# A change to a kernel

A Trainium2 kernel in raw Bass. Each change is traced through the code before it is run; then its result is given, and at the end why.

## The inputs

From the reference program:

~~~python
kernel_name = 'mk_adaln_attn_ffn_d1_seqx_r8_0e911f'
~~~

The reference program's inputs, by name, type and shape:

~~~text
x: float32 [32, 32, 128]
itok_B_0_15: int32 [32]
itok_B_0_2: int32 [32]
L0_cond_weights: float32 [16, 128, 128]
L0_cond_b: float32 [16, 128]
L0_attn_time_decay: float32 [128]
L0_attn_time_first: float32 [128]
L0_attn_time_mix_key: float32 [1, 1, 128]
L0_attn_time_mix_value: float32 [1, 1, 128]
L0_attn_time_mix_receptance: float32 [1, 1, 128]
L0_attn_w_key: float32 [128, 128]
L0_attn_w_value: float32 [128, 128]
L0_attn_w_receptance: float32 [128, 128]
L0_attn_w_output: float32 [128, 128]
L0_attn_rms_key: float32 [128]
L0_attn_rms_value: float32 [128]
L0_attn_rms_receptance: float32 [128]
L0_attn_rms_output: float32 [128]
L0_cond2_W1: float32 [128, 32]
L0_cond2_b1: float32 [32]
L0_cond2_v: float32 [32]
L0_ffn_shared_gate: float32 [128, 352]
L0_ffn_shared_up: float32 [128, 352]
L0_ffn_shared_down: float32 [352, 128]
L0_ffn_routed_gate: float32 [7, 128, 352]
L0_ffn_routed_up: float32 [7, 128, 352]
L0_ffn_routed_down: float32 [7, 352, 128]
L0_ffn_Wr: float32 [128, 7]
L0_ffn_routing_bias: float32 [7]
~~~

## The kernel

This version passes the check below. Parts that the changes do not touch are left out, as marked.

~~~python
from contextlib import ExitStack
import concourse.bass as bass
from concourse import mybir
ALU = mybir.AluOpType
ACT = mybir.ActivationFunctionType
AX_X = mybir.AxisListType.X
F32 = mybir.dt.float32
F32R = mybir.dt.float32r
BF16 = mybir.dt.bfloat16
I32 = mybir.dt.int32
P = 128
B, T, D = 32, 32, 128
SUBJECTS = 16
GATHER = {"vector": (0, 7), "scalar": (7, 13), "gpsimd": (13, 16)}
TILES = B * T // P
HALVES = 2
HB = B // HALVES
HT = TILES // HALVES
N = HB * T
TP = T + 1
HID = 352
CH = [(0, 128), (128, 128), (256, HID - 256)]
NCH = len(CH)
E_ROUTED = 7
E_ALL = E_ROUTED + 1
A_DIM = 32
GU = 2 * HID
PACK = GU + NCH * D
ROUND = 12582912.0
RMS_EPS = 1e-8
TINY = 1e-5
WIDE = 128
BIG = 1e30
COL = {n: i for i, n in enumerate(
    ["decay", "first", "mix_k", "mix_v", "mix_r", "rms_k", "rms_v", "rms_r", "rms_o"])}
def adaln_attention_ffn(nc, x, x_t, subject, prompt_type, cond, cols, attn_w, w1, b1_v,
                        router_w, router_b, experts, out):
    ctx = ExitStack()
    with ctx:
        def sb(name, shape, dt=F32):
            return ctx.enter_context(nc.sbuf_tensor(name, shape, dt))
        def sem(name):
            return ctx.enter_context(nc.semaphore(name))
# ... lines 44 to 48 left out
        vec = sb("vec", [P, len(COL)])
# ... lines 50 to 76 left out
        scan_w = sb("scan_w", [P, HB, TP])
# ... lines 78 to 86 left out
        mixed = sb("mixed", [P, HALVES, 3, N])
        square = sb("square", [P, HALVES, 3, N])
        weighted = sb("weighted", [P, HALVES, 3, N])
        scaled = mixed
        quant = sb("quant", [P, HALVES, 3, N], BF16)
        stat = sb("stat", [P, HALVES, 8, 3 * HT])
        back = square
        k_pad = sb("k_pad", [P, HALVES, HB, TP])
        val, rec, exp_r = (shifted[:, :, m, :] for m in range(3))
        eps = sb("eps", [P, HALVES, HB, TP])
        dec_arg, new_arg = weighted[:, :, 1, :], weighted[:, :, 2, :]
        dec_pad = sb("dec_pad", [P, HALVES, HB, TP])
        new_pad = sb("new_pad", [P, HALVES, HB, TP])
        newv_pad = sb("newv_pad", [P, HALVES, HB, TP])
        alpha = sb("alpha", [P, HALVES, HB, TP])
        beta = sb("beta", [P, HALVES, HB, TP])
        tau, arg = mixed[:, :, 0, :], mixed[:, :, 1:3, :]
        e12 = sb("e12", [P, HALVES, 2, N])
        prod = cond_w[:].rearrange("p b d -> p (b d)")[:, 0:HALVES * 4 * N].rearrange(
            "p (h k n) -> p h k n", h=HALVES, k=4)
        mixed_o = weighted[:, :, 2, :]
# ... lines 108 to 133 left out
        ps = [ctx.enter_context(nc.psum_tensor(f"ps{i}", [P, 512], F32)) for i in range(8)]
        gate_ps, up_ps, bc_ps, acc_ps = ps[0:2], ps[2:4], ps[4:6], ps[6:8]
        def tiles(ap):
            return ap.rearrange("p (n c) -> p n c", n=HT)
        def steps(ap):
            return ap.rearrange("p (b t) -> p b t", t=T)
        def lane(ap, n):
            return ap.broadcast_to([P, n])
        names = """in_subj in_xt in_vec in_aw in_small in_x in_type in_cond stored
            const_ready zero_ready ident_ready one_less_done decay_done log_w_ready scan_ready abs_ready
            tot_ready w_q_ready back_ready penalty_ready count_ready ptype_ready
            h_ps h_ready shift_ready mix_ready square_ready weighted_ready weighted_t sumsq_ready
            meansq_ready rms_ready scale_ready scale_bc quant_ready proj_ready back_bc back_sb
            k_ready r_ready exp_r_ready dec_arg_ready new_arg_ready dec_ready new_ready
            arg_ready e12_ready o_ready sq_o wo_ready wo_t sumsq_o meansq_o rms_o scale_o
            bc_o quant_o out_ps x2_ready x2_t_ps x2_t_ready w1_ps tanh_ready score_ps
            soft_arg exp_s blocks_ready pooled_ps y_ready y_hi_ready y_split logit_ps
# ... lines 151 to 156 left out
        def gather(name, engine, eng, copy, between=lambda: None):
            first, end = GATHER[name]
            eng.wait_ge(s["in_subj"], 16)
            who = [nc.values_load_multi_w_load_instructions(
                subj[0:1, half * HB + first:half * HB + end], engines=[engine], min_val=0,
                max_val=SUBJECTS - 1, skip_runtime_bounds_check_because=table)[1]
                for half in range(HALVES)]
            eng.wait_ge(s["in_cond"], 16)
            for half in range(HALVES):
                if half:
                    between()
                for k in range(end - first):
                    b = half * HB + first + k
                    copy(cond_w[:, b:b + 1, :], cond_all[:, bass.ds(who[half][k], 1), :]
                         ).then_inc(gathered[name], 1)
# ... lines 172 to 205 left out
        def _(pool):
            step = [0]
            def then(ins):
                step[0] += 1
                ins.then_inc(s["pool_step"], 1)
                pool.wait_ge(s["pool_step"], step[0])
# ... lines 212 to 243 left out
            def term(dst, kind, rows):
                then(pool.tensor_tensor(dst[:], is_kind[:, kind, :].unsqueeze(2).broadcast_to(shape),
                                        rows[:].unsqueeze(1).broadcast_to(shape), ALU.mult))
# ... lines 247 to 251 left out
            pool.tensor_scalar(penalty[:], mask[:], BIG, -BIG, ALU.mult, ALU.add
                               ).then_inc(s["penalty_ready"], 1)
            for half in range(HALVES):
                pool.wait_ge(s["meansq_ready"], half + 1)
                pool.tensor_tensor(stat[:, half, 1, :], stat[:, half, 0, :], neg_half[:], ALU.pow
                                   ).then_inc(s["rms_ready"], 1)
            for half in range(HALVES):
                pool.wait_ge(s["meansq_o"], half + 1)
                pool.tensor_tensor(stat[:, half, 1, 0:HT], stat[:, half, 0, 0:HT], neg_half[:, 0:HT],
                                   ALU.pow).then_inc(s["rms_o"], 1)
            def split(e, pair, b):
                w = raw[:, b, :]
                pool.wait_ge(expert_in[b], (pair + 1) * 16)
                pool.tensor_tensor(w_hi[b][:], w, zero_col[:].broadcast_to([P, PACK]), ALU.add).then_inc(s["pool_in"], 1)
                pool.wait_ge(s["pool_in"], e + 1)
                pool.tensor_tensor(w_lo[b][:], w, w_hi[b][:].bitcast(F32), ALU.subtract
                                   ).then_inc(s["weight_split"], 1)
# ... lines 269 to 275 left out
        def _(act):
# ... lines 277 to 281 left out
            def per_half(f):
                for half in range(HALVES):
                    f(half)
            def shift(half):
                act.wait_ge(s["h_ready"], half + 1)
                act.wait_ge(s["one_less_done"], 1)
                for m in range(3):
                    act.activation(steps(shifted[:, half, m, :]), h_pad[:, half, :, 0:T], ACT.Identity,
                                   scale=one_less[:, m:m + 1]).then_inc(s["shift_ready"], 1)
            def squares(half):
                for m in range(3):
                    act.wait_ge(s["mix_ready"], 3 * half + m + 1)
                    act.activation(square[:, half, m, :], mixed[:, half, m, :], ACT.Square
                                   ).then_inc(s["square_ready"], 1)
# ... lines 296 to 298 left out
            def backs(half):
                for m in range(3):
                    act.wait_ge(s["back_bc"], 3 * half + m + 1)
                    act.activation(back[:, half, m, :], ps[4 * half][:], ACT.Copy
                                   ).then_inc(s["back_sb"], 1)
            per_half(backs)
            def exps(half):
# ... lines 306 to 311 left out
                for j in range(2):
                    act.wait_ge(s["arg_ready"], 2 * half + j + 1)
                    act.activation(e12[:, half, j, :], arg[:, half, j, :], ACT.Exp
                                   ).then_inc(s["e12_ready"], 1)
                act.wait_ge(s["r_ready"], half + 1)
                act.activation(exp_r[:, half, :], rec[:, half, :], ACT.Exp, scale=-1.0
                               ).then_inc(s["exp_r_ready"], 1)
            per_half(exps)
            def square_o(half):
                act.wait_ge(s["o_ready"], half + 1)
                act.activation(square[:, half, 0, :], mixed_o[:, half, :], ACT.Square
                               ).then_inc(s["sq_o"], 1)
            per_half(square_o)
            def pool_in(half):
                act.wait_ge(s["x2_t_ps"], half + 1)
                act.activation(x2_t[:, half, :], ps[4 * half + 1][:], ACT.Copy
                               ).then_inc(s["x2_t_ready"], 1)
                act.wait_ge(s["w1_ps"], half + 1)
                act.wait_ge(s["in_small"], 64)
                act.activation(tanh_t[:, half, :], ps[4 * half + 2][0:A_DIM, :], ACT.Tanh,
                               bias=b1v[:, 0:1]).then_inc(s["tanh_ready"], 1)
            per_half(pool_in)
            def softmax(half):
                act.wait_ge(s["soft_arg"], half + 1)
                act.activation(soft[:, half], scores[:, half], ACT.Exp).then_inc(s["exp_s"], 1)
            per_half(softmax)
            def y_copy(half):
                act.wait_ge(s["pooled_ps"], half + 1)
                act.activation(y[:, half, :], ps[4 * half + 1][:], ACT.Copy).then_inc(s["y_ready"], 1)
                act.activation(y_hi[:, half, :], ps[4 * half + 1][:], ACT.Copy
                               ).then_inc(s["y_hi_ready"], 1)
# ... lines 343 to 346 left out
            def yw_high(n, b):
                act.wait_ge(s["yw_ready"], n + 1)
                act.activation(yw_hi[b][:], yw, ACT.Copy).then_inc(s["yw_hi_ready"], 1)
            def chunk(q, b, c):
                rows = CH[c][1]
                act.wait_ge(s["gu_ready"], q + 1)
                act.activation(silu[0:rows, b, :], gate_ps[b][0:rows, :], ACT.Silu
                               ).then_inc(s["silu_ready"], 1)
            def high(q, b, c):
                rows = CH[c][1]
                act.wait_ge(s["hid_ready"], q + 1)
                act.activation(hid_hi[c][0:rows, :], hid[0:rows, b, :], ACT.Copy
                               ).then_inc(s["hid_hi_ready"], 1)
# ... lines 360 to 382 left out
        def _(v):
            step = [0]
            def then(ins):
                step[0] += 1
                ins.then_inc(s["vec_step"], 1)
                v.wait_ge(s["vec_step"], step[0])
            def weight_sums():
                v.wait_ge(s["in_aw"], 16)
                v.tensor_reduce(abs_sum[:], aw[:], AX_X, ALU.add, apply_absolute_value=True
                                ).then_inc(s["abs_ready"], 1)
            gather("vector", mybir.EngineType.DVE, v, v.tensor_copy, weight_sums)
            v.wait_ge(s["in_vec"], 16)
            v.tensor_scalar(one_less[:], vec[:, 2:5], -1.0, 1.0, ALU.mult, ALU.add
                            ).then_inc(s["one_less_done"], 1)
            v.wait_ge(s["decay_done"], 1)
            v.tensor_scalar(log_w[:], decay[:], -1.0, None, ALU.mult).then_inc(s["log_w_ready"], 1)
            v.wait_ge(s["log_w_ready"], 1)
            v.wait_ge(s["const_ready"], 10)
# ... lines 401 to 413 left out
            def per_half(f):
                for half in range(HALVES):
                    f(half)
            def h_out(half):
                v.wait_ge(s["h_ps"], half + 1)
                v.tensor_tensor(h_pad[:, half, :, 1:TP], steps(ps[4 * half][:]),
                                cond_w[:, half * HB:(half + 1) * HB, D:D + 1].broadcast_to([P, HB, T]),
                                ALU.add).then_inc(s["h_ready"], 1)
            def mix(half):
                v.wait_ge(s["h_ready"], half + 1)
                for m in range(3):
                    v.wait_ge(s["shift_ready"], 3 * half + m + 1)
                    v.scalar_tensor_tensor(out=steps(mixed[:, half, m, :]), in0=h_pad[:, half, :, 1:TP],
                                           scalar=vec[:, 2 + m:3 + m], in1=steps(shifted[:, half, m, :]),
                                           op0=ALU.mult, op1=ALU.add).then_inc(s["mix_ready"], 1)
                for m in range(3):
                    v.wait_ge(s["mix_ready"], 3 * half + m + 1)
                    v.tensor_scalar(weighted[:, half, m, :], mixed[:, half, m, :], vec[:, 5 + m:6 + m],
                                    None, ALU.mult).then_inc(s["weighted_ready"], 1)
            for half in range(HALVES):
                h_out(half)
                mix(half)
            def row_sums(half, n, sumsq, meansq_sem, turned):
                v.wait_ge(sumsq[0], half + 1)
                v.tensor_scalar(stat[:, half, 0, 0:n], sumsq[1], 1.0 / D, RMS_EPS, ALU.mult, ALU.add
                                ).then_inc(meansq_sem, 1)
                for m in range(n // HT):
                    v.wait_ge(turned, n // HT * half + m + 1)
                    last = v.tensor_reduce(stat[:, half, 2, HT * m:HT * m + HT],
                                           tiles(ps[4 * half + 1 + m][:]), AX_X, ALU.max,
                                           apply_absolute_value=True)
                then(last)
            def scale_rows(half, n, rms_sem, back_w, done):
                st = stat[:, half]
                v.wait_ge(rms_sem, half + 1)
                then(v.tensor_tensor(st[:, 3, 0:n], st[:, 2, 0:n], st[:, 1, 0:n], ALU.mult))
                then(v.tensor_scalar(st[:, 4, 0:n], st[:, 3, 0:n], TINY, None, ALU.max))
                then(v.reciprocal(st[:, 5, 0:n], st[:, 4, 0:n]))
                v.scalar_tensor_tensor(out=st[:, 6, 0:n], in0=st[:, 1, 0:n], scalar=127.0,
                                       in1=st[:, 5, 0:n], op0=ALU.mult, op1=ALU.mult).then_inc(done, 1)
                v.tensor_tensor(st[:, 7, 0:n].rearrange("p (m n) -> p m n", n=HT),
                                st[:, 4, 0:n].rearrange("p (m n) -> p m n", n=HT), back_w,
                                ALU.mult).then_inc(done, 1)
# ... lines 457 to 461 left out
                scale_rows(half, 3 * HT, s["rms_ready"],
                           w_back[:, 0:3].unsqueeze(2).broadcast_to([P, 3, HT]), s["scale_ready"])
            def quantise(half):
                for m in range(3):
                    v.wait_ge(s["scale_bc"], 3 * half + m + 1)
                    v.wait_ge(s["weighted_ready"], 3 * half + m + 1)
                    then(v.tensor_tensor(scaled[:, half, m, :], weighted[:, half, m, :],
                                         ps[4 * half + 1 + m][:], ALU.mult))
                    v.tensor_scalar(quant[:, half, m, :], scaled[:, half, m, :], ROUND, -ROUND,
                                    ALU.add, ALU.add).then_inc(s["quant_ready"], 1)
            per_half(quantise)
            def wkv_args(half):
                v.wait_ge(s["proj_ready"], 3 * half + 1)
                v.wait_ge(s["back_sb"], 3 * half + 1)
                v.tensor_tensor(k_pad[:, half, :, 1:TP], steps(ps[4 * half + 1][:]),
                                steps(back[:, half, 0, :]), ALU.mult).then_inc(s["k_ready"], 1)
                v.wait_ge(s["k_ready"], half + 1)
                v.wait_ge(s["scan_ready"], 1)
                flat = "p b t -> p (b t)"
                then(v.tensor_tensor_scan(eps[:, half].rearrange(flat), scan_w[:].rearrange(flat),
                                          k_pad[:, half].rearrange(flat), 0.0, ALU.add, ALU.max))
                old, new, k = eps[:, half, :, 0:T], eps[:, half, :, 1:TP], k_pad[:, half, :, 1:TP]
                v.tensor_tensor(steps(dec_arg[:, half, :]), old, new, ALU.subtract
                                ).then_inc(s["dec_arg_ready"], 1)
                v.tensor_tensor(steps(new_arg[:, half, :]), k, new, ALU.subtract
                                ).then_inc(s["new_arg_ready"], 1)
                then(v.scalar_tensor_tensor(out=steps(tau[:, half, :]), in0=k, scalar=vec[:, 1:2],
                                            in1=old, op0=ALU.add, op1=ALU.max))
                v.tensor_tensor(steps(arg[:, half, 0, :]), old, steps(tau[:, half, :]), ALU.subtract
                                ).then_inc(s["arg_ready"], 1)
                v.scalar_tensor_tensor(out=steps(arg[:, half, 1, :]), in0=k, scalar=vec[:, 1:2],
                                       in1=steps(tau[:, half, :]), op0=ALU.add, op1=ALU.subtract
                                       ).then_inc(s["arg_ready"], 1)
                v.wait_ge(s["proj_ready"], 3 * half + 3)
                v.wait_ge(s["back_sb"], 3 * half + 3)
                v.tensor_tensor(rec[:, half, :], ps[4 * half + 3][:], back[:, half, 2, :], ALU.mult
                                ).then_inc(s["r_ready"], 1)
                then(v.tensor_tensor(val[:, half, :], ps[4 * half + 2][:], back[:, half, 1, :], ALU.mult))
            per_half(wkv_args)
            def wkv(half):
                flat = "p b t -> p (b t)"
                v.wait_ge(s["new_ready"], half + 1)
                v.wait_ge(s["dec_ready"], half + 1)
                then(v.tensor_tensor(newv_pad[:, half, :, 1:TP], new_pad[:, half, :, 1:TP],
                                     steps(val[:, half, :]), ALU.mult))
                v.tensor_tensor_scan(beta[:, half].rearrange(flat), dec_pad[:, half].rearrange(flat),
                                     new_pad[:, half].rearrange(flat), 0.0, ALU.mult, ALU.add)
                then(v.tensor_tensor_scan(alpha[:, half].rearrange(flat), dec_pad[:, half].rearrange(flat),
                                          newv_pad[:, half].rearrange(flat), 0.0, ALU.mult, ALU.add))
                v.wait_ge(s["e12_ready"], 2 * half + 2)
                pr = prod[:, half]
                e1, e2 = e12[:, half, 0, :], e12[:, half, 1, :]
                v.tensor_tensor(steps(pr[:, 0, :]), steps(e1), beta[:, half, :, 0:T], ALU.mult)
                v.tensor_tensor(steps(pr[:, 1, :]), steps(e1), alpha[:, half, :, 0:T], ALU.mult)
                then(v.tensor_tensor(pr[:, 2, :], e2, val[:, half, :], ALU.mult))
                then(v.tensor_tensor(pr[:, 0, :], pr[:, 0, :], e2, ALU.add))
                v.wait_ge(s["exp_r_ready"], half + 1)
                then(v.scalar_tensor_tensor(out=pr[:, 3, :], in0=exp_r[:, half, :], scalar=1.0,
                                            in1=pr[:, 0, :], op0=ALU.add, op1=ALU.mult))
                v.reciprocal(pr[:, 0, :], pr[:, 3, :])
                then(v.tensor_tensor(pr[:, 1, :], pr[:, 1, :], pr[:, 2, :], ALU.add))
                v.tensor_tensor(mixed_o[:, half, :], pr[:, 1, :], pr[:, 0, :], ALU.mult
                                ).then_inc(s["o_ready"], 1)
                v.wait_ge(s["o_ready"], half + 1)
                v.tensor_scalar(weighted[:, half, 0, :], mixed_o[:, half, :], vec[:, 8:9], None, ALU.mult
                                ).then_inc(s["wo_ready"], 1)
            per_half(wkv)
            def scales_o(half):
                row_sums(half, HT, (s["sumsq_o"], ps[4 * half][:, 0:HT]), s["meansq_o"], s["wo_t"])
                scale_rows(half, HT, s["rms_o"], w_back[:, 3:4].unsqueeze(2).broadcast_to([P, 1, HT]),
                           s["scale_o"])
            per_half(scales_o)
            def quantise_o(half):
                v.wait_ge(s["bc_o"], half + 1)
                then(v.tensor_tensor(scaled[:, half, 0, :], weighted[:, half, 0, :],
                                     ps[4 * half + 2][:], ALU.mult))
                v.tensor_scalar(quant[:, half, 0, :], scaled[:, half, 0, :], ROUND, -ROUND,
                                ALU.add, ALU.add).then_inc(s["quant_o"], 1)
            per_half(quantise_o)
            def residual(half):
                v.wait_ge(s["out_ps"], half + 1)
                v.wait_ge(s["in_x"], 16)
                for n in range(HT):
                    t = half * HT + n
                    last = v.scalar_tensor_tensor(out=x2[:, t, :], in0=ps[4 * half + 3][:, n * D:(n + 1) * D],
                                                  scalar=stat[:, half, 7, n:n + 1], in1=x_tok[:, t, :],
                                                  op0=ALU.mult, op1=ALU.add)
                last.then_inc(s["x2_ready"], 1)
            per_half(residual)
            v.wait_ge(s["penalty_ready"], 1)
            v.tensor_reduce(count[:], mask[:], AX_X, ALU.add).then_inc(s["count_ready"], 1)
            def soft_in(half):
                v.wait_ge(s["score_ps"], half + 1)
                for g in range(4):
                    r = slice(32 * g, 32 * g + 32)
                    last = v.tensor_tensor(scores[r, half], tiles(ps[4 * half][:])[r, :, 32 * g:32 * g + 32],
                                           penalty[r, half * HT:(half + 1) * HT, :], ALU.add)
                then(last)
                then(v.tensor_reduce(row[:, half, 0, :], scores[:, half], AX_X, ALU.max))
                v.tensor_tensor(scores[:, half], scores[:, half],
                                row[:, half, 0, :].unsqueeze(2).broadcast_to([P, HT, T]), ALU.subtract
                                ).then_inc(s["soft_arg"], 1)
            per_half(soft_in)
            def soft_out(half):
                v.wait_ge(s["exp_s"], half + 1)
                v.wait_ge(s["count_ready"], 1)
                then(v.tensor_reduce(row[:, half, 1, :], soft[:, half], AX_X, ALU.add))
                then(v.tensor_tensor(row[:, half, 2, :], row[:, half, 1, :],
                                     count[:, half * HT:(half + 1) * HT], ALU.mult))
                then(v.reciprocal(row[:, half, 3, :], row[:, half, 2, :]))
                then(v.tensor_tensor(soft_n[:, half], soft[:, half],
                                     row[:, half, 3, :].unsqueeze(2).broadcast_to([P, HT, T]), ALU.mult))
                for g in range(4):
                    r = slice(32 * g, 32 * g + 32)
                    last = v.transpose(blocks[r, half, :, 32 * g:32 * g + 32], soft_n[r, half])
                last.then_inc(s["blocks_ready"], 1)
            per_half(soft_out)
            def y_low(half):
                v.wait_ge(s["y_hi_ready"], half + 1)
                v.tensor_tensor(y_lo[:, half, :], y[:, half, :], y_hi[:, half, :].bitcast(F32),
                                ALU.subtract).then_inc(s["y_split"], 1)
            per_half(y_low)
            wide = [P, TILES, E_ROUTED]
            ge, gt = gate_e, gate_t
            def over(k):
                return gt[:, k, :].unsqueeze(2).broadcast_to(wide)
# ... lines 588 to 598 left out
            def largest(k, probs):
                then(v.tensor_reduce(gt[:, k, :], ge[:, probs], AX_X, ALU.max))
                then(v.tensor_tensor(ge[:, 4], ge[:, probs], over(k), ALU.is_equal))
                then(v.tensor_tensor(ge[:, 4], ge[:, 4], rk, ALU.mult))
                then(v.tensor_reduce(gt[:, 2 + k, :], ge[:, 4], AX_X, ALU.max))
                then(v.tensor_tensor(ge[:, 5 + 2 * k], rk, over(2 + k), ALU.is_equal))
# ... lines 605 to 613 left out
            def yw_product(n, b):
                v.wait_ge(s["bc_ready"], n - 1)
                v.wait_ge(s["yw_split"], n - 1)
                v.tensor_tensor(yw, y[:, b, :], bc_ps[b][:], ALU.mult).then_inc(s["yw_ready"], 1)
            def yw_low(n, b):
                v.wait_ge(s["yw_hi_ready"], n - 1)
                v.tensor_tensor(yw_lo[b][:], yw, yw_hi[b][:].bitcast(F32), ALU.subtract
                                ).then_inc(s["yw_split"], 1)
            def product(q, b, c):
                rows = CH[c][1]
                v.wait_ge(s["silu_ready"], q + 1)
                if not isinstance(q, int) or q > 1:
                    v.wait_ge(s["hid_split"], q - 1)
                v.tensor_tensor(hid[0:rows, b, :], silu[0:rows, b, :], up_ps[b][0:rows, :], ALU.mult
                                ).then_inc(s["hid_ready"], 1)
            def low(q, b, c):
                rows = CH[c][1]
                v.wait_ge(s["hid_hi_ready"], q + 1)
                v.tensor_tensor(hid_lo[c][0:rows, :], hid[0:rows, b, :],
                                hid_hi[c][0:rows, :].bitcast(F32), ALU.subtract
                                ).then_inc(s["hid_split"], 1)
            def column(e, half):
                v.tensor_copy(route_col[:, half, :].unsqueeze(2),
                              route[:, half * HT:(half + 1) * HT, bass.ds(e - 1, 1)]
                              ).then_inc(s["column_ready"], 1)
# ... lines 639 to 672 left out
        def _(pe):
            def per_half(f):
                for half in range(HALVES):
                    f(half)
            def spread(bank, column):
                for n in range(HT):
                    last = pe.transpose(bank[:, n * P:(n + 1) * P], lane(column(n), P), ident[:])
                return last
# ... lines 681 to 695 left out
            def sum_squares(bank, column, squares):
                for n in range(HT):
                    at = column + n
                    last = pe.matmul(bank[:, at:at + WIDE], squares[:, n * P:(n + 1) * P],
                                     ones[:, 0:WIDE], start=True, stop=True)
                return last
            def turn(half):
                for m in range(3):
                    pe.wait_ge(s["square_ready"], 3 * half + m + 1)
                    last = sum_squares(ps[4 * half], m * HT, square[:, half, m, :])
                    if m == 2:
                        last.then_inc(s["sumsq_ready"], 1)
                    pe.wait_ge(s["weighted_ready"], 3 * half + m + 1)
                    for n in range(HT):
                        last = pe.transpose(ps[4 * half + 1 + m][:, n * P:(n + 1) * P],
                                            weighted[:, half, m, n * P:(n + 1) * P], ident[:])
                    last.then_inc(s["weighted_t"], 1)
            per_half(turn)
            def scale_out(half):
                pe.wait_ge(s["scale_ready"], 2 * half + 2)
                for m in range(3):
                    spread(ps[4 * half + 1 + m],
                           lambda n: stat[:, half, 6, m * HT + n:m * HT + n + 1]
                           ).then_inc(s["scale_bc"], 1)
# ... lines 720 to 731 left out
            def turn_o(half):
                pe.wait_ge(s["wo_ready"], half + 1)
                for n in range(HT):
                    last = pe.transpose(ps[4 * half + 1][:, n * P:(n + 1) * P],
                                        weighted[:, half, 0, n * P:(n + 1) * P], ident[:])
                last.then_inc(s["wo_t"], 1)
                pe.wait_ge(s["sq_o"], half + 1)
                sum_squares(ps[4 * half], 0, square[:, half, 0, :]).then_inc(s["sumsq_o"], 1)
            per_half(turn_o)
            def scale_out_o(half):
                pe.wait_ge(s["scale_o"], 2 * half + 2)
                spread(ps[4 * half + 2], lambda n: stat[:, half, 6, n:n + 1]).then_inc(s["bc_o"], 1)
            per_half(scale_out_o)
            def project_o(half):
                pe.wait_ge(s["quant_o"], half + 1)
                for n in range(HT):
                    last = pe.matmul(ps[4 * half + 3][:, n * D:(n + 1) * D],
                                     quant[:, half, 0, n * P:(n + 1) * P], w_q[:, 3, :],
                                     start=True, stop=True)
                last.then_inc(s["out_ps"], 1)
            per_half(project_o)
            def x2_turn(half):
                pe.wait_ge(s["x2_ready"], half + 1)
                for n in range(HT):
                    last = pe.transpose(ps[4 * half + 1][:, n * P:(n + 1) * P], x2[:, half * HT + n, :],
                                        ident[:])
                last.then_inc(s["x2_t_ps"], 1)
            per_half(x2_turn)
            pe.wait_ge(s["in_small"], 64)
            def score(half):
                pe.wait_ge(s["x2_t_ready"], half + 1)
                pe.matmul(ps[4 * half + 2][0:A_DIM, :], w1_sb[:], x2_t[:, half, :], start=True, stop=True
                          ).then_inc(s["w1_ps"], 1)
            per_half(score)
            def score_rows(half):
                pe.wait_ge(s["tanh_ready"], half + 1)
                pe.matmul(ps[4 * half][:], b1v[:, 1:2].broadcast_to([A_DIM, P]), tanh_t[:, half, :],
                          start=True, stop=True).then_inc(s["score_ps"], 1)
            per_half(score_rows)
            def pooled(half):
                pe.wait_ge(s["blocks_ready"], half + 1)
                for n in range(HT):
                    last = pe.matmul(ps[4 * half + 1][:, n * P:(n + 1) * P], x2[:, half * HT + n, :],
                                     blocks[:, half, n, :], start=True, stop=True)
                last.then_inc(s["pooled_ps"], 1)
            per_half(pooled)
            def logits(half):
                pe.wait_ge(s["y_ready"], half + 1)
                if half == 0:
                    pe.wait_ge(s["soft_arg"], 2)
                for n in range(HT):
                    at = (half * HT + n) * E_ROUTED
                    last = pe.matmul(ps[4][:, at:at + E_ROUTED], y[:, half, n * P:(n + 1) * P], wr[:],
                                     start=True, stop=True)
                last.then_inc(s["logit_ps"], 1)
            per_half(logits)
            def spread_route(n, half):
                pe.wait_ge(s["column_ready"], n - 1)
                spread(bc_ps[half], lambda t: route_col[:, half, t:t + 1]).then_inc(s["bc_ready"], 1)
            def three(bank, lhs, rhs, start, stop):
                for k, (a, b) in enumerate(((0, 0), (0, 1), (1, 0))):
                    last = pe.matmul(bank, lhs[a], rhs[b], start=start and k == 0, stop=stop and k == 2,
                                     skip_group_check=not start)
                return last
            def gate_up(buf, w, half, c, up_in):
                at, rows = CH[c]
                three(gate_ps[buf][0:rows, :], (w_hi[w][:, at:at + rows], w_lo[w][:, at:at + rows]),
                      (y_hi[:, half, :], y_lo[:, half, :]), True, True)
                at += HID
                three(up_ps[buf][0:rows, :], (w_hi[w][:, at:at + rows], w_lo[w][:, at:at + rows]),
                      up_in, True, True).then_inc(s["gu_ready"], 1)
            def down(w, half, c, stop):
                rows = CH[c][1]
                at = GU + c * D
                return three(acc_ps[half][:], (w_hi[w][0:rows, at:at + D], w_lo[w][0:rows, at:at + D]),
                             (hid_hi[c][0:rows, :], hid_lo[c][0:rows, :]), False, stop)
# ... lines 808 to 842 left out
            def out_turn(half):
                pe.wait_ge(s["acc_out"], half + 1)
                for n in range(HT):
                    last = pe.transpose(ps[half][:, n * P:(n + 1) * P], acc_sb[:, half, n * P:(n + 1) * P],
                                        ident[:])
                last.then_inc(s["out_t"], 1)
            per_half(out_turn)
def kernel(**inputs):
# ... lines 851 to 855 left out
    def experts_of(kind):
        return np.concatenate([a["L0_ffn_shared_" + kind][None], a["L0_ffn_routed_" + kind]])
# ... lines 858 to 881 left out
    for name, value in arrays.items():
        value = np.ascontiguousarray(value)
        feed["in_" + name] = value
        args.append(nc.dram_tensor("in_" + name, value.shape, mybir.dt.from_np(value.dtype),
                                   kind="ExternalInput").ap())
    out = nc.dram_tensor("out_0", (B, T, D), F32, kind="ExternalOutput").ap()
# ... lines 888 to 890 left out
~~~

## The check

Each version is built for the chip and then run in the instruction-level simulator with its race detector on. The run must end, and the outputs must be finite and agree with the reference within bounds. A version can fail by a data race, a semaphore race, a deadlock, NaN or inf, wrong values, a read of memory that it has not written, or a refusal by the build. The simulator fills memory that was never written with NaN and refuses most reads of bytes that still belong to an earlier tile.

## Change 1, to the kernel above

~~~diff
--- before.py
+++ after.py
@@ -142,9 +142,9 @@
         names = """in_subj in_xt in_vec in_aw in_small in_x in_type in_cond stored
             const_ready zero_ready ident_ready one_less_done decay_done log_w_ready scan_ready abs_ready
             tot_ready w_q_ready back_ready penalty_ready count_ready ptype_ready
-            h_ps h_ready shift_ready mix_ready square_ready weighted_ready weighted_t sumsq_ready
+            h_ps h_ready shift_ready mix_ready square_ready weighted_ready weighted_r weighted_t sumsq_ready
             meansq_ready rms_ready scale_ready scale_bc quant_ready proj_ready back_bc back_sb
-            k_ready r_ready exp_r_ready dec_arg_ready new_arg_ready dec_ready new_ready
+            k_ready eps_ready val_ready newv_ready e2v_ready r_ready exp_r_ready dec_arg_ready new_arg_ready dec_ready new_ready
             arg_ready e12_ready o_ready sq_o wo_ready wo_t sumsq_o meansq_o rms_o scale_o
             bc_o quant_o out_ps x2_ready x2_t_ps x2_t_ready w1_ps tanh_ready score_ps
             soft_arg exp_s blocks_ready pooled_ps y_ready y_hi_ready y_split logit_ps
@@ -252,9 +252,26 @@
             pool.tensor_scalar(penalty[:], mask[:], BIG, -BIG, ALU.mult, ALU.add
                                ).then_inc(s["penalty_ready"], 1)
             for half in range(HALVES):
+                pool.wait_ge(s["mix_ready"], 3 * half + 3)
+                pool.tensor_tensor(weighted[:, half, 2, :], mixed[:, half, 2, :],
+                                   vec[:, 7:8].broadcast_to([P, N]), ALU.mult
+                                   ).then_inc(s["weighted_r"], 1)
+            for half in range(HALVES):
                 pool.wait_ge(s["meansq_ready"], half + 1)
                 pool.tensor_tensor(stat[:, half, 1, :], stat[:, half, 0, :], neg_half[:], ALU.pow
                                    ).then_inc(s["rms_ready"], 1)
+            for half in range(HALVES):
+                pool.wait_ge(s["eps_ready"], half + 1)
+                pool.tensor_tensor(steps(new_arg[:, half, :]), k_pad[:, half, :, 1:TP],
+                                   eps[:, half, :, 1:TP], ALU.subtract).then_inc(s["new_arg_ready"], 1)
+            for half in range(HALVES):
+                pool.wait_ge(s["new_ready"], half + 1)
+                pool.wait_ge(s["val_ready"], half + 1)
+                pool.tensor_tensor(newv_pad[:, half, :, 1:TP], new_pad[:, half, :, 1:TP],
+                                   steps(val[:, half, :]), ALU.mult).then_inc(s["newv_ready"], 1)
+                pool.wait_ge(s["e12_ready"], 2 * half + 2)
+                pool.tensor_tensor(prod[:, half, 2, :], e12[:, half, 1, :], val[:, half, :], ALU.mult
+                                   ).then_inc(s["e2v_ready"], 1)
             for half in range(HALVES):
                 pool.wait_ge(s["meansq_o"], half + 1)
                 pool.tensor_tensor(stat[:, half, 1, 0:HT], stat[:, half, 0, 0:HT], neg_half[:, 0:HT],
@@ -317,24 +334,31 @@
                 act.activation(exp_r[:, half, :], rec[:, half, :], ACT.Exp, scale=-1.0
                                ).then_inc(s["exp_r_ready"], 1)
             per_half(exps)
-            def square_o(half):
+            def weigh_o(half):
                 act.wait_ge(s["o_ready"], half + 1)
+                act.activation(weighted[:, half, 0, :], mixed_o[:, half, :], ACT.Identity,
+                               scale=vec[:, 8:9]).then_inc(s["wo_ready"], 1)
                 act.activation(square[:, half, 0, :], mixed_o[:, half, :], ACT.Square
                                ).then_inc(s["sq_o"], 1)
-            per_half(square_o)
-            def pool_in(half):
+            per_half(weigh_o)
+            def x2_copy(half):
                 act.wait_ge(s["x2_t_ps"], half + 1)
                 act.activation(x2_t[:, half, :], ps[4 * half + 1][:], ACT.Copy
                                ).then_inc(s["x2_t_ready"], 1)
+            def score_tanh(half):
                 act.wait_ge(s["w1_ps"], half + 1)
                 act.wait_ge(s["in_small"], 64)
                 act.activation(tanh_t[:, half, :], ps[4 * half + 2][0:A_DIM, :], ACT.Tanh,
                                bias=b1v[:, 0:1]).then_inc(s["tanh_ready"], 1)
-            per_half(pool_in)
             def softmax(half):
                 act.wait_ge(s["soft_arg"], half + 1)
                 act.activation(soft[:, half], scores[:, half], ACT.Exp).then_inc(s["exp_s"], 1)
-            per_half(softmax)
+            x2_copy(0)
+            score_tanh(0)
+            x2_copy(1)
+            softmax(0)
+            score_tanh(1)
+            softmax(1)
             def y_copy(half):
                 act.wait_ge(s["pooled_ps"], half + 1)
                 act.activation(y[:, half, :], ps[4 * half + 1][:], ACT.Copy).then_inc(s["y_ready"], 1)
@@ -390,6 +414,10 @@
                 v.wait_ge(s["in_aw"], 16)
                 v.tensor_reduce(abs_sum[:], aw[:], AX_X, ALU.add, apply_absolute_value=True
                                 ).then_inc(s["abs_ready"], 1)
+            def note(ins):
+                step[0] += 1
+                ins.then_inc(s["vec_step"], 1)
+                return step[0]
             gather("vector", mybir.EngineType.DVE, v, v.tensor_copy, weight_sums)
             v.wait_ge(s["in_vec"], 16)
             v.tensor_scalar(one_less[:], vec[:, 2:5], -1.0, 1.0, ALU.mult, ALU.add
@@ -426,13 +454,17 @@
                     v.scalar_tensor_tensor(out=steps(mixed[:, half, m, :]), in0=h_pad[:, half, :, 1:TP],
                                            scalar=vec[:, 2 + m:3 + m], in1=steps(shifted[:, half, m, :]),
                                            op0=ALU.mult, op1=ALU.add).then_inc(s["mix_ready"], 1)
-                for m in range(3):
+            def weigh(half):
+                for m in range(2):
                     v.wait_ge(s["mix_ready"], 3 * half + m + 1)
                     v.tensor_scalar(weighted[:, half, m, :], mixed[:, half, m, :], vec[:, 5 + m:6 + m],
                                     None, ALU.mult).then_inc(s["weighted_ready"], 1)
-            for half in range(HALVES):
-                h_out(half)
-                mix(half)
+            h_out(0)
+            mix(0)
+            h_out(1)
+            weigh(0)
+            mix(1)
+            weigh(1)
             def row_sums(half, n, sumsq, meansq_sem, turned):
                 v.wait_ge(sumsq[0], half + 1)
                 v.tensor_scalar(stat[:, half, 0, 0:n], sumsq[1], 1.0 / D, RMS_EPS, ALU.mult, ALU.add
@@ -462,13 +494,18 @@
                 scale_rows(half, 3 * HT, s["rms_ready"],
                            w_back[:, 0:3].unsqueeze(2).broadcast_to([P, 3, HT]), s["scale_ready"])
             def quantise(half):
-                for m in range(3):
-                    v.wait_ge(s["scale_bc"], 3 * half + m + 1)
-                    v.wait_ge(s["weighted_ready"], 3 * half + m + 1)
-                    then(v.tensor_tensor(scaled[:, half, m, :], weighted[:, half, m, :],
-                                         ps[4 * half + 1 + m][:], ALU.mult))
-                    v.tensor_scalar(quant[:, half, m, :], scaled[:, half, m, :], ROUND, -ROUND,
-                                    ALU.add, ALU.add).then_inc(s["quant_ready"], 1)
+                got = [0] * 3
+                for m in range(4):
+                    if m < 3:
+                        v.wait_ge(s["scale_bc"], 3 * half + m + 1)
+                        v.wait_ge(*((s["weighted_ready"], 2 * half + m + 1) if m < 2 else
+                                    (s["weighted_r"], half + 1)))
+                        got[m] = note(v.tensor_tensor(scaled[:, half, m, :], weighted[:, half, m, :],
+                                                      ps[4 * half + 1 + m][:], ALU.mult))
+                    if m:
+                        v.wait_ge(s["vec_step"], got[m - 1])
+                        v.tensor_scalar(quant[:, half, m - 1, :], scaled[:, half, m - 1, :], ROUND, -ROUND,
+                                        ALU.add, ALU.add).then_inc(s["quant_ready"], 1)
             per_half(quantise)
             def wkv_args(half):
                 v.wait_ge(s["proj_ready"], 3 * half + 1)
@@ -478,15 +515,17 @@
                 v.wait_ge(s["k_ready"], half + 1)
                 v.wait_ge(s["scan_ready"], 1)
                 flat = "p b t -> p (b t)"
-                then(v.tensor_tensor_scan(eps[:, half].rearrange(flat), scan_w[:].rearrange(flat),
-                                          k_pad[:, half].rearrange(flat), 0.0, ALU.add, ALU.max))
+                v.tensor_tensor_scan(eps[:, half].rearrange(flat), scan_w[:].rearrange(flat),
+                                     k_pad[:, half].rearrange(flat), 0.0, ALU.add, ALU.max
+                                     ).then_inc(s["eps_ready"], 1)
+                v.wait_ge(s["eps_ready"], half + 1)
                 old, new, k = eps[:, half, :, 0:T], eps[:, half, :, 1:TP], k_pad[:, half, :, 1:TP]
+                got_tau = note(v.scalar_tensor_tensor(out=steps(tau[:, half, :]), in0=k,
+                                                      scalar=vec[:, 1:2], in1=old,
+                                                      op0=ALU.add, op1=ALU.max))
                 v.tensor_tensor(steps(dec_arg[:, half, :]), old, new, ALU.subtract
                                 ).then_inc(s["dec_arg_ready"], 1)
-                v.tensor_tensor(steps(new_arg[:, half, :]), k, new, ALU.subtract
-                                ).then_inc(s["new_arg_ready"], 1)
-                then(v.scalar_tensor_tensor(out=steps(tau[:, half, :]), in0=k, scalar=vec[:, 1:2],
-                                            in1=old, op0=ALU.add, op1=ALU.max))
+                v.wait_ge(s["vec_step"], got_tau)
                 v.tensor_tensor(steps(arg[:, half, 0, :]), old, steps(tau[:, half, :]), ALU.subtract
                                 ).then_inc(s["arg_ready"], 1)
                 v.scalar_tensor_tensor(out=steps(arg[:, half, 1, :]), in0=k, scalar=vec[:, 1:2],
@@ -496,48 +535,53 @@
                 v.wait_ge(s["back_sb"], 3 * half + 3)
                 v.tensor_tensor(rec[:, half, :], ps[4 * half + 3][:], back[:, half, 2, :], ALU.mult
                                 ).then_inc(s["r_ready"], 1)
-                then(v.tensor_tensor(val[:, half, :], ps[4 * half + 2][:], back[:, half, 1, :], ALU.mult))
+                v.tensor_tensor(val[:, half, :], ps[4 * half + 2][:], back[:, half, 1, :], ALU.mult
+                                ).then_inc(s["val_ready"], 1)
             per_half(wkv_args)
-            def wkv(half):
+            def wkv_sums(half):
                 flat = "p b t -> p (b t)"
                 v.wait_ge(s["new_ready"], half + 1)
                 v.wait_ge(s["dec_ready"], half + 1)
-                then(v.tensor_tensor(newv_pad[:, half, :, 1:TP], new_pad[:, half, :, 1:TP],
-                                     steps(val[:, half, :]), ALU.mult))
-                v.tensor_tensor_scan(beta[:, half].rearrange(flat), dec_pad[:, half].rearrange(flat),
-                                     new_pad[:, half].rearrange(flat), 0.0, ALU.mult, ALU.add)
-                then(v.tensor_tensor_scan(alpha[:, half].rearrange(flat), dec_pad[:, half].rearrange(flat),
-                                          newv_pad[:, half].rearrange(flat), 0.0, ALU.mult, ALU.add))
+                got_beta = note(v.tensor_tensor_scan(
+                    beta[:, half].rearrange(flat), dec_pad[:, half].rearrange(flat),
+                    new_pad[:, half].rearrange(flat), 0.0, ALU.mult, ALU.add))
+                v.wait_ge(s["newv_ready"], half + 1)
+                got_alpha = note(v.tensor_tensor_scan(
+                    alpha[:, half].rearrange(flat), dec_pad[:, half].rearrange(flat),
+                    newv_pad[:, half].rearrange(flat), 0.0, ALU.mult, ALU.add))
                 v.wait_ge(s["e12_ready"], 2 * half + 2)
                 pr = prod[:, half]
                 e1, e2 = e12[:, half, 0, :], e12[:, half, 1, :]
-                v.tensor_tensor(steps(pr[:, 0, :]), steps(e1), beta[:, half, :, 0:T], ALU.mult)
-                v.tensor_tensor(steps(pr[:, 1, :]), steps(e1), alpha[:, half, :, 0:T], ALU.mult)
-                then(v.tensor_tensor(pr[:, 2, :], e2, val[:, half, :], ALU.mult))
-                then(v.tensor_tensor(pr[:, 0, :], pr[:, 0, :], e2, ALU.add))
+                v.wait_ge(s["vec_step"], got_beta)
+                weight = note(v.tensor_tensor(steps(pr[:, 0, :]), steps(e1), beta[:, half, :, 0:T], ALU.mult))
+                v.wait_ge(s["vec_step"], got_alpha)
+                value = note(v.tensor_tensor(steps(pr[:, 1, :]), steps(e1), alpha[:, half, :, 0:T], ALU.mult))
+                v.wait_ge(s["vec_step"], weight)
+                weight = note(v.tensor_tensor(pr[:, 0, :], pr[:, 0, :], e2, ALU.add))
+                v.wait_ge(s["vec_step"], value)
+                v.wait_ge(s["e2v_ready"], half + 1)
+                note(v.tensor_tensor(pr[:, 1, :], pr[:, 1, :], pr[:, 2, :], ALU.add))
+                v.wait_ge(s["vec_step"], weight)
                 v.wait_ge(s["exp_r_ready"], half + 1)
-                then(v.scalar_tensor_tensor(out=pr[:, 3, :], in0=exp_r[:, half, :], scalar=1.0,
-                                            in1=pr[:, 0, :], op0=ALU.add, op1=ALU.mult))
-                v.reciprocal(pr[:, 0, :], pr[:, 3, :])
-                then(v.tensor_tensor(pr[:, 1, :], pr[:, 1, :], pr[:, 2, :], ALU.add))
+                return note(v.scalar_tensor_tensor(out=pr[:, 3, :], in0=exp_r[:, half, :], scalar=1.0,
+                                                   in1=pr[:, 0, :], op0=ALU.add, op1=ALU.mult))
+            def wkv_quotient(half, divisor):
+                pr = prod[:, half]
+                v.wait_ge(s["vec_step"], divisor)
+                then(v.reciprocal(pr[:, 0, :], pr[:, 3, :]))
                 v.tensor_tensor(mixed_o[:, half, :], pr[:, 1, :], pr[:, 0, :], ALU.mult
                                 ).then_inc(s["o_ready"], 1)
-                v.wait_ge(s["o_ready"], half + 1)
-                v.tensor_scalar(weighted[:, half, 0, :], mixed_o[:, half, :], vec[:, 8:9], None, ALU.mult
-                                ).then_inc(s["wo_ready"], 1)
-            per_half(wkv)
-            def scales_o(half):
+            def row_sums_o(half):
                 row_sums(half, HT, (s["sumsq_o"], ps[4 * half][:, 0:HT]), s["meansq_o"], s["wo_t"])
+            def scale_rows_o(half):
                 scale_rows(half, HT, s["rms_o"], w_back[:, 3:4].unsqueeze(2).broadcast_to([P, 1, HT]),
                            s["scale_o"])
-            per_half(scales_o)
             def quantise_o(half):
                 v.wait_ge(s["bc_o"], half + 1)
                 then(v.tensor_tensor(scaled[:, half, 0, :], weighted[:, half, 0, :],
                                      ps[4 * half + 2][:], ALU.mult))
                 v.tensor_scalar(quant[:, half, 0, :], scaled[:, half, 0, :], ROUND, -ROUND,
                                 ALU.add, ALU.add).then_inc(s["quant_o"], 1)
-            per_half(quantise_o)
             def residual(half):
                 v.wait_ge(s["out_ps"], half + 1)
                 v.wait_ge(s["in_x"], 16)
@@ -547,7 +591,16 @@
                                                   scalar=stat[:, half, 7, n:n + 1], in1=x_tok[:, t, :],
                                                   op0=ALU.mult, op1=ALU.add)
                 last.then_inc(s["x2_ready"], 1)
-            per_half(residual)
+            wkv_quotient(0, wkv_sums(0))
+            divisor = wkv_sums(1)
+            row_sums_o(0)
+            wkv_quotient(1, divisor)
+            scale_rows_o(0)
+            quantise_o(0)
+            row_sums_o(1)
+            residual(0)
+            scale_rows_o(1)
+            quantise_o(1)
             v.wait_ge(s["penalty_ready"], 1)
             v.tensor_reduce(count[:], mask[:], AX_X, ALU.add).then_inc(s["count_ready"], 1)
             def soft_in(half):
@@ -561,7 +614,6 @@
                 v.tensor_tensor(scores[:, half], scores[:, half],
                                 row[:, half, 0, :].unsqueeze(2).broadcast_to([P, HT, T]), ALU.subtract
                                 ).then_inc(s["soft_arg"], 1)
-            per_half(soft_in)
             def soft_out(half):
                 v.wait_ge(s["exp_s"], half + 1)
                 v.wait_ge(s["count_ready"], 1)
@@ -575,7 +627,10 @@
                     r = slice(32 * g, 32 * g + 32)
                     last = v.transpose(blocks[r, half, :, 32 * g:32 * g + 32], soft_n[r, half])
                 last.then_inc(s["blocks_ready"], 1)
-            per_half(soft_out)
+            residual(1)
+            for half in range(HALVES):
+                soft_in(half)
+                soft_out(half)
             def y_low(half):
                 v.wait_ge(s["y_hi_ready"], half + 1)
                 v.tensor_tensor(y_lo[:, half, :], y[:, half, :], y_hi[:, half, :].bitcast(F32),
@@ -705,7 +760,8 @@
                     last = sum_squares(ps[4 * half], m * HT, square[:, half, m, :])
                     if m == 2:
                         last.then_inc(s["sumsq_ready"], 1)
-                    pe.wait_ge(s["weighted_ready"], 3 * half + m + 1)
+                    pe.wait_ge(*((s["weighted_ready"], 2 * half + m + 1) if m < 2 else
+                                 (s["weighted_r"], half + 1)))
                     for n in range(HT):
                         last = pe.transpose(ps[4 * half + 1 + m][:, n * P:(n + 1) * P],
                                             weighted[:, half, m, n * P:(n + 1) * P], ident[:])
@@ -737,11 +793,9 @@
                 last.then_inc(s["wo_t"], 1)
                 pe.wait_ge(s["sq_o"], half + 1)
                 sum_squares(ps[4 * half], 0, square[:, half, 0, :]).then_inc(s["sumsq_o"], 1)
-            per_half(turn_o)
             def scale_out_o(half):
                 pe.wait_ge(s["scale_o"], 2 * half + 2)
                 spread(ps[4 * half + 2], lambda n: stat[:, half, 6, n:n + 1]).then_inc(s["bc_o"], 1)
-            per_half(scale_out_o)
             def project_o(half):
                 pe.wait_ge(s["quant_o"], half + 1)
                 for n in range(HT):
@@ -749,32 +803,41 @@
                                      quant[:, half, 0, n * P:(n + 1) * P], w_q[:, 3, :],
                                      start=True, stop=True)
                 last.then_inc(s["out_ps"], 1)
-            per_half(project_o)
             def x2_turn(half):
                 pe.wait_ge(s["x2_ready"], half + 1)
                 for n in range(HT):
                     last = pe.transpose(ps[4 * half + 1][:, n * P:(n + 1) * P], x2[:, half * HT + n, :],
                                         ident[:])
                 last.then_inc(s["x2_t_ps"], 1)
-            per_half(x2_turn)
-            pe.wait_ge(s["in_small"], 64)
             def score(half):
+                pe.wait_ge(s["in_small"], 64)
                 pe.wait_ge(s["x2_t_ready"], half + 1)
                 pe.matmul(ps[4 * half + 2][0:A_DIM, :], w1_sb[:], x2_t[:, half, :], start=True, stop=True
                           ).then_inc(s["w1_ps"], 1)
-            per_half(score)
             def score_rows(half):
                 pe.wait_ge(s["tanh_ready"], half + 1)
                 pe.matmul(ps[4 * half][:], b1v[:, 1:2].broadcast_to([A_DIM, P]), tanh_t[:, half, :],
                           start=True, stop=True).then_inc(s["score_ps"], 1)
-            per_half(score_rows)
             def pooled(half):
                 pe.wait_ge(s["blocks_ready"], half + 1)
                 for n in range(HT):
                     last = pe.matmul(ps[4 * half + 1][:, n * P:(n + 1) * P], x2[:, half * HT + n, :],
                                      blocks[:, half, n, :], start=True, stop=True)
                 last.then_inc(s["pooled_ps"], 1)
-            per_half(pooled)
+            turn_o(0)
+            scale_out_o(0)
+            turn_o(1)
+            project_o(0)
+            x2_turn(0)
+            scale_out_o(1)
+            score(0)
+            project_o(1)
+            score_rows(0)
+            x2_turn(1)
+            score(1)
+            score_rows(1)
+            pooled(0)
+            pooled(1)
             def logits(half):
                 pe.wait_ge(s["y_ready"], half + 1)
                 if half == 0:
~~~

### Trace

1. Hunks in order.
- Names: adds `weighted_r`, `eps_ready`, `val_ready`, `newv_ready`, `e2v_ready`.
- Pool: writes `weighted[:, half, 2]`, `new_arg`, `newv_pad` and `prod[:, half, 2]`, in three new loops.
- ACT: `weigh_o` writes `weighted[:, half, 0]`; `pool_in` is split and interleaved with `softmax`.
- DVE: `note` is added; `weigh` covers m 0 and 1; `quantise` is skewed by one; `wkv_args` moves `tau` forward.
- DVE: `wkv` is split into sums and quotient; the o stages, `residual`, `soft_in` and `soft_out` are interleaved.
- PE: `turn` waits change; the tail runs over banks 0-3 and 4-7 in a new order.

2. Who orders `weighted[:, half, 2]`? Pool waits `mix_ready` 3, then 6, so `mixed[:, half, 2]` is complete. Its `vec[:, 7:8]` read follows the DVE's `v.wait_ge(s["in_vec"], 16)` through that same increment. PE and DVE wait `weighted_r` 1, 2. DVE's `scaled` m=2 overwrites `mixed[:, half, 2]` only after `weighted_r`, so Pool has finished reading. All operands are SBUF, as GpSimd needs.

3. Do the `weighted_ready` counts hold? `weigh` adds 2 per half: half 0 gives 1, 2 and half 1 gives 3, 4. Waits are `2 * half + m + 1`, giving 1, 2, 3, 4 in both PE and `quantise`. `weighted_t` is still 3 per half. DVE order h_out(0), mix(0), h_out(1), weigh(0) needs nothing produced by weigh(0) before it: ACT's shift(1) needs `h_ready` 2, and squares(0) needs `mix_ready` 3. Neither waits on a weighted value.

4. Skewed `quantise`: m=0 writes scaled 0; m=1 writes scaled 1, waits `got[0]`, writes quant 0; m=2 does quant 1; m=3 waits `got[2]`, writes quant 2. `vec_step` is raised only on the strict-FIFO DVE, so a wait for `got[m-1]` cannot be met by another producer. `quant_ready` still rises in m order, and each rise follows the matching PSUM read of `ps[4*half+1+m]`.

5. `new_arg` is `weighted[:, half, 2]`. Could Pool overwrite it under a reader? PE's transposes ended before DVE passed `turned`. DVE's product ended before `got[2]`. Both precede `eps_ready`, on which Pool waits. `k_pad` is complete because the scan waited `k_ready`. The ACT wait on `new_arg_ready` lies in `exps`, partly left out; one Pool increment per half preserves its count.

6. In `wkv_args`, `tau` and `dec_arg` both read `eps` after `eps_ready`. `arg[0]` reads `tau` after `got_tau`. `tau` lies in mixed 0, `arg` in mixed 1 and 2, `dec_arg` in weighted 1: disjoint from Pool's write. `val` lies in shifted 0 and `rec` in shifted 1, whose readers were the earlier mixes.

7. Pool's third loop: `new_ready` covers `new_pad` and `val_ready` covers `val`. `newv_pad` columns 1:TP are new while column 0 keeps its earlier initialisation. DVE's alpha scan waits `newv_ready`. `prod[:, half, 2]` overlays `cond_w`: is that still read? 2*4*512 = 4096 elements per partition are overlaid. The last printed reader is h_out(1), whose completion precedes mix(1), hence `eps_ready`; PE's products feeding `h_ps` finished earlier. `cond_product` is partly left out, but `h_ps` follows from its output.

8. `wkv_sums`: beta product waits `got_beta`, alpha product waits `got_alpha`, the denominator add waits `weight`, the numerator add waits `value` and `e2v_ready`. The numerator note is discarded. Does the quotient see it? `divisor` is a later count on the same FIFO counter, so waiting for it includes the numerator. The reciprocal is followed by `then`. For half 0 the quotient follows at once; for half 1, row_sums_o(0) intervenes and touches only half 0 statistics.

9. `weigh_o` writes weighted 0 after `o_ready`. Its old readers, PE's turn and DVE's quantise, finished before. The new readers are PE via `wo_ready`, and `quantise_o`, which comes after DVE waited `wo_t`. Square 0 is `back` 0, last read for k, also before `o_ready`. ACT's `vec` pointer is ordered likewise. The scale-only Identity computes the same product.

10. Does the new order deadlock? ACT exps(1) precedes weigh_o(0); its inputs come from wkv_args(1), and Pool's eps loop covers both halves before waiting `new_ready`. Pool then needs `e12_ready` 2 and 4, both from exps, before `meansq_o`.
- DVE row_sums_o(0) needs PE turn_o(0), which needs weigh_o(0) and `o_ready` 1: available.
- scale_rows_o(0) gives `scale_o` 2, PE gives `bc_o` 1, quantise_o(0) gives `quant_o` 1. row_sums_o(1) needs turn_o(1), placed before project_o(0); it needs `o_ready` 2, already issued.
- residual(0) needs `out_ps` 1; PE x2_turn(0) follows, then scale_out_o(1) needs `scale_o` 4 from scale_rows_o(1), next on DVE.

11. Tail: PE score(0) needs x2_copy(0); project_o(1) needs quantise_o(1), whose `bc_o` 2 came earlier. score_rows(0) needs score_tanh(0). x2_turn(1) needs residual(1), which precedes soft_in(0). ACT x2_copy(1) then softmax(0) needs soft_in(0), which needs `score_ps` 1, already issued. score_tanh(1) gets `w1_ps` 2 from score(1), which needs only `x2_t_ready` 2. soft_out(0) needs `exp_s` 1; soft_in(1) gets `score_ps` 2; softmax(1) gets `soft_arg` 2. Every chain ends.

12. Banks in half 0, with half 1 the same plus 4:
- ps[1]: row_sums_o read ends before x2_turn(0), via `x2_ready`; x2_copy read ends before pooled(0), since score(0) waited `x2_t_ready`.
- ps[2]: quantise_o read precedes score(0).
- ps[0]: row sums precede score_rows(0). ps[3]: written by project_o, read by residual.
- ps[4]: logits still waits `soft_arg` 2, so soft_in(1) has read it.
The Trainium skill's bank × quadrant rule is met, since cross-half work uses different banks.

13. Does residual(0) see `stat[:, 0, 7]`, written without `then`? PE waited `scale_o` 2 before `bc_o` and `out_ps`, so `out_ps` 1 carries that completion. Half 1 follows with 4. The Trainium skill warns that VectorE's drain does not protect a same-engine read-after-write; this semaphore chain does. `count` is guarded by `count_ready`.

14. No fault found. Storage behind `x2`, `x2_t`, `scores` and `soft` is left out, so an overlay there cannot be traced. The riskiest new access is Pool's `prod[:, half, 2]` over `cond_w`, closed for its reader by `v.wait_ge(s["e2v_ready"], half + 1)` and for its old contents by `eps_ready`. The forecast is a pass.

Verdict before the run: it passes the check (chance of passing: 87 in 100).

### Result

The version passed the check.

## Why change 1 passed

A near version failed with a data race:

~~~text
RaceCondition: Single-core race (core 0)
WRITE(mixed) without proper synchronization with prior op READ(mixed) which is Pool instruction #53, but this WRITE is only synchronized with Pool instructions through #52.
Prior Instruction I-237 :  PL TensorScalarPtr wait:S[scaled_ready]>=2 out=[dt.bfloat16@quant_set+512:[[3072, 128], [1, 512]]] in=[dt.float32@mixed_set+512:[[3072, 128], [1, 512]], 12582912, -12582912] op0=AluOpType.add reverse0=False op1=AluOpType.add reverse1=False apply_transpose=False is_tensor_scalar_addr=False is_scalar_tensor_tensor=False is_tensor_tensor_scan=False negate_second_output=False  update:S[quant_ready]++1
[cut]
~~~

From that version to this one (the hunks that bear on the fault; 3 others are left out):

~~~diff
--- before.py
+++ after.py
@@ -253,17 +253,12 @@
                                ).then_inc(s["penalty_ready"], 1)
             for half in range(HALVES):
-                for m in range(3):
-                    pool.wait_ge(s["mix_ready"], 3 * half + m + 1)
-                    pool.tensor_scalar(weighted[:, half, m, :], mixed[:, half, m, :], vec[:, 5 + m:6 + m],
-                                       None, ALU.mult).then_inc(s["weighted_ready"], 1)
+                pool.wait_ge(s["mix_ready"], 3 * half + 3)
+                pool.tensor_tensor(weighted[:, half, 2, :], mixed[:, half, 2, :],
+                                   vec[:, 7:8].broadcast_to([P, N]), ALU.mult
+                                   ).then_inc(s["weighted_r"], 1)
             for half in range(HALVES):
                 pool.wait_ge(s["meansq_ready"], half + 1)
                 pool.tensor_tensor(stat[:, half, 1, :], stat[:, half, 0, :], neg_half[:], ALU.pow
                                    ).then_inc(s["rms_ready"], 1)
-            for half in range(HALVES):
-                for m in range(3):
-                    pool.wait_ge(s["scaled_ready"], 3 * half + m + 1)
-                    pool.tensor_scalar(quant[:, half, m, :], scaled[:, half, m, :], ROUND, -ROUND,
-                                       ALU.add, ALU.add).then_inc(s["quant_ready"], 1)
             for half in range(HALVES):
                 pool.wait_ge(s["eps_ready"], half + 1)
@@ -492,9 +495,16 @@
                            w_back[:, 0:3].unsqueeze(2).broadcast_to([P, 3, HT]), s["scale_ready"])
             def quantise(half):
-                for m in range(3):
-                    v.wait_ge(s["scale_bc"], 3 * half + m + 1)
-                    v.wait_ge(s["weighted_ready"], 3 * half + m + 1)
-                    v.tensor_tensor(scaled[:, half, m, :], weighted[:, half, m, :],
-                                    ps[4 * half + 1 + m][:], ALU.mult).then_inc(s["scaled_ready"], 1)
+                got = [0] * 3
+                for m in range(4):
+                    if m < 3:
+                        v.wait_ge(s["scale_bc"], 3 * half + m + 1)
+                        v.wait_ge(*((s["weighted_ready"], 2 * half + m + 1) if m < 2 else
+                                    (s["weighted_r"], half + 1)))
+                        got[m] = note(v.tensor_tensor(scaled[:, half, m, :], weighted[:, half, m, :],
+                                                      ps[4 * half + 1 + m][:], ALU.mult))
+                    if m:
+                        v.wait_ge(s["vec_step"], got[m - 1])
+                        v.tensor_scalar(quant[:, half, m - 1, :], scaled[:, half, m - 1, :], ROUND, -ROUND,
+                                        ALU.add, ALU.add).then_inc(s["quant_ready"], 1)
             per_half(quantise)
             def wkv_args(half):
~~~

`arg` is a view of `mixed[:, :, 1:3]`, and `scaled` is `mixed` itself, so the reuse of those bytes is the tight place. `wkv_args` writes `arg[:, half, 0, :]` after waiting for `proj_ready` only up to `3 * half + 1`. The wait for `3 * half + 3` comes later.

In the near version the rounding that reads `scaled` ran on Pool. The message names Pool #53, which waits `scaled_ready` >= 2 and reads offset 512, that is half 0, m=1. The unordered write is synchronized only through #52, by Pool's order the m=0 rounding. The write is cut from the message; likely it is the DVE's `arg[:, 0, 0, :]`. The link from `quant_ready` to `proj_ready` runs through PE's projection, which is not printed.

In the passing version the rounding is the DVE's own `v.tensor_scalar(quant[:, half, m - 1, :], scaled[:, half, m - 1, :], ...)`. It is issued before `wkv_args` on the same queue. `v.wait_ge(s["vec_step"], got_tau)` then waits for a later DVE instruction before `arg` is written. The deciding rule comes from the message: a write must be ordered after every earlier read on another engine, and a wait reaching an earlier Pool instruction does not cover the next. That VectorE is strict FIFO is from the Trainium skill's TensorE page.

On a chip. No chip run of this version is shown, and a pass in the simulator leaves that open.

The trace in hindsight. The forecast was right, but by an incomplete route. Steps 4 and 6 came nearest: step 4 follows the rounding, and step 6 places `arg` in mixed 1 and 2, yet neither asks whether the rounding's read of those bytes is over. Step 14 named `prod` over `cond_w` as the riskiest instead.

Step 11, "needs only `x2_t_ready` 2": `score` also waits `in_small` >= 64, already met in `score(0)`. Step 12, "cross-half work uses different banks": `logits(0)` writes `ps[4]`, a bank of half 1, and is guarded by `soft_arg` 2.

Steps 5, 7 and 10 leaned on `exps`, which is partly left out, and on `cond_product`, which step 7 calls partly left out although no line of it is printed. The pass settles, for the simulator, the open overlay of `x2`, `x2_t`, `scores` and `soft`.

To carry over. When a read of a reused buffer moves to another engine, or back, check each later writer of every alias of it against that read, slice by slice, and see that the wait reaches the last reading instruction and not just the first.
